# A change to a kernel

A Trainium2 kernel in raw Bass. Each change is traced through the code before it is run; then its result is given, and at the end why.

## The kernel

This version passes the check below. Parts that the changes do not touch are left out, as marked.

~~~python
import concourse.bass as bass
from concourse import mybir
from contextlib import ExitStack, contextmanager
def gps_layer_program(nc, x, src, dst, edge_weight, w_gnn, w_qkv, w_out, gamma, w_router, w_up, w_down,
                      x_out, support_table, edge_table, norm_table):
    f32, i32, u8 = mybir.dt.float32, mybir.dt.int32, mybir.dt.uint8
    ALU, ACT, AX = mybir.AluOpType, mybir.ActivationFunctionType, mybir.AxisListType
    L = 128
    N, D = x.shape
    T = 25
    P = N // T
    E = src.shape[0]
    C = E // P
    DC = D // L
    HEADS, DH = 8, 32
    HPC = L // DH
    XP = w_router.shape[1]
    H = w_up.shape[3] // 2
    HB = H // 2
    HC = -(-H // L)
    HL = H - (HC - 1) * L
    EPS = 1e-05
    SCALE = DH ** -0.5
    ROUND = 1.5 * 2.0 ** 23
    GU = 8
    GTURNS = -(-((E + T * (L - 1)) // L) // GU)
    NCH = GTURNS * GU
    NBLK = (2 * N + XP * (L - 1)) // L
    SA, SB_ = 13, 12
    SU = SA + SB_
    STURNS = C // SU
    SFIRST = 8
    ROW = 128
    QK = 4
    GB = 5
    assert STURNS * SU == C and P * T == N and P * C == E and T % GB == 0 and T % 2 and NBLK % 2 == 0
    ctx = ExitStack()
    with ctx:
        def sb(name, shape, dt=f32):
            return ctx.enter_context(nc.sbuf_tensor(name, shape, dt))
        def sem(name):
            return ctx.enter_context(nc.semaphore(name))
        acc = sb("acc", [P, T, D])
        norm_all = sb("norm", [L, T * D])
        norm = norm_all[0:P, :].rearrange("p (t d) -> p t d", d=D)
# ... lines 46 to 50 left out
        upper = sb("upper", [P, P])
        ones = sb("ones", [P, L])
        lane_row = sb("lane_row", [L, L])
        lane_no = lane_row[:, 0:P]
        chunk_tile = sb("chunk_tile", [1, NCH], i32)
        block_expert = sb("block_expert", [1, NBLK], i32)
        small = sb("small", [L, 960])
        WUP, WDN = XP * DC * 2 * H, XP * HC * D
        arena = sb("arena", [L, WUP + WDN])
        wup = arena[:, 0:WUP]
        wdn = arena[:, WUP:WUP + WDN]
        at = [0]
        def carve(cols, rows=L):
            a = at[0]
            at[0] += cols
            assert at[0] <= WUP + WDN
            return arena[0:rows, a:a + cols]
        src_i, dst_i = carve(C, P).bitcast(i32), carve(C, P).bitcast(i32)
        wgt = carve(C, P)
        tile_of = carve(C, P)
        row_of = carve(C, P)
        rank = carve(C, P)
        tmp = carve(C, P)
        tmp2 = carve(C, P)
        MW = C // 4 + 1
        masks = carve(T * MW, P).bitcast(u8)
        mask = [masks[:, b * 4 * MW:b * 4 * MW + C] for b in range(T)]
        zeros = carve(NCH * 2)
        chunk_no = carve(NCH, T)
        chunk_reached = carve(NCH, T)
        wqkvg = carve(DC * 4 * D).rearrange("p (c n) -> p c n", c=DC)
        wout_sb = carve(DC * D).rearrange("p (c n) -> p c n", c=DC)
        gamma_sb = carve(D, P)
        row_in = [carve(D, P), carve(D, P)]
        row_T = [carve(DC * P).rearrange("p (c n) -> p c n", c=DC) for _ in range(2)]
        Q = carve(T * D, P)
        K = carve(T * D, P)
        V = carve(T * DC * (L + 1), P)
        V4 = V.rearrange("p (t c n) -> p t c n", c=DC, n=L + 1)
        kmax = carve(D, P)
        kshift = carve(D, P)
        kmaxb = carve(DC * P).rearrange("p (c n) -> p c n", c=DC)
        context_sb = carve(DC * L).rearrange("p (c n) -> p c n", c=DC)
        ctxT = carve(DC * L).rearrange("p (c n) -> p c n", c=DC)
        mix_w = carve(DC * D).rearrange("p (c n) -> p c n", c=DC)
        WORK = 2 * D + DC * L + 3 * H + HC * L + 2 * D
        work = sb("work", [L, WORK])
        rec_in = work[:, 0:NCH * 2]
        gidx = work[:, NCH * 2:NCH * 3].bitcast(i32)
        edge_row = work[:, NCH * 3:NCH * 4]
        edge_target = work[:, NCH * 4:NCH * 5]
        rec = work[0:P, NCH * 5:NCH * 5 + 2 * C]
        slot_i = work[0:P, NCH * 5 + 2 * C:NCH * 5 + 3 * C].bitcast(i32)
        wat = [0]
        def wcarve(cols):
            a = wat[0]
            wat[0] += cols
            assert wat[0] <= WORK
            return work[:, a:a + cols]
        X = [wcarve(D), wcarve(D)]
        XT = wcarve(DC * L).rearrange("p (c n) -> p c n", c=DC)
        silu = wcarve(H).rearrange("p (a n) -> p a n", a=2)
        G = [wcarve(H), wcarve(H)]
        GT = wcarve(HC * L).rearrange("p (c n) -> p c n", c=HC)
        Y = [wcarve(D), wcarve(D)]
# ... lines 116 to 121 left out
        def s_carve(cols, rows=L):
            a = so[0]
            so[0] += cols
            assert so[0] <= 960
            return small[0:rows, a:a + cols]
        tile_no = s_carve(T)
        count = s_carve(T, P)
# ... lines 129 to 145 left out
        block_no = s_carve(NBLK, P)
        block_reached = s_carve(NBLK, XP)
        small_map = s_carve(2)
# ... lines 149 to 153 left out
        TX = T * XP
        rw = work[0:P, 0:7 * TX + 4 * T]
        def r3(n):
            return rw[:, n * TX:(n + 1) * TX].rearrange("p (t e) -> p t e", e=XP)
# ... lines 158 to 165 left out
        ps = ctx.enter_context(nc.psum_tensor("ps", [L, 8, 512], f32))
# ... lines 167 to 174 left out
        s_const = sem("s_const")
        s_pool = sem("s_pool")
        s_dve = sem("s_dve")
        s_act = sem("s_act")
        count_ready = sem("count_ready")
        base_ready = sem("base_ready")
        slots_ready = sem("slots_ready")
        rec_weights_ready = sem("rec_weights_ready")
        zeros_ready = sem("zeros_ready")
        scattered = [sem("scattered0"), sem("scattered1")]
        var_ready = sem("var_ready")
        std_ready = sem("std_ready")
        xn_ready = sem("xn_ready")
        xnT_psum = sem("xnT_psum")
        xnT_ready = sem("xnT_ready")
        proj_ready = sem("proj_ready")
        proj_free_act = sem("proj_free_act")
        proj_free_dve = sem("proj_free_dve")
        q_shifted = sem("q_shifted")
# ... lines 194 to 215 left out
        map_step = sem("map_step")
# ... lines 217 to 247 left out
        def apart(eng):
            eng.sem_inc(s_idle, 1)
        class Steps:
            def __init__(self, eng, s):
                self.eng, self.s, self.n = eng, s, 0
            def mark(self, ins):
                ins.then_inc(self.s, 1)
                self.n = self.n + 1
                return self.n
            def wait(self, but=0):
                self.eng.wait_ge(self.s, self.n - but)
            def link(self, ins):
                self.mark(ins)
                self.wait()
            def link_apart(self, ins):
                self.link(ins)
                apart(self.eng)
            @contextmanager
            def loop(self, start, end, per):
                base = self.n
                with self.eng.Fori(start, end) as i:
                    self.n = base + (i - start) * per
                    yield i
                self.n = base + (end - start) * per
# ... lines 272 to 277 left out
        SPLIT = P // 16 * 16
        @block.sync
        def _(sp):
            sp.dma_start(src_i, src.rearrange("(p c) -> p c", c=C)).then_inc(s_edges, 16)
            sp.dma_start(dst_i, dst.rearrange("(p c) -> p c", c=C)).then_inc(s_edges, 16)
            sp.dma_start(wgt, edge_weight.rearrange("(p c) -> p c", c=C)).then_inc(s_edges, 16)
            sp.dma_start(accf[0:SPLIT], x_rows[0:SPLIT]).then_inc(s_x, 16)
            sp.dma_start(accf[SPLIT:P], x_rows[SPLIT:P]).then_inc(s_x2, 16)
            sp.dma_start(wqkvg[:, :, 0:D], w_gnn.rearrange("(c p) n -> p c n", p=L)).then_inc(s_w, 16)
            wq = w_qkv.rearrange("(c p) n -> p c n", p=L)
            sp.dma_start(wqkvg[:, :, D:2 * D], wq[:, :, 2 * D:3 * D]).then_inc(s_w, 16)
            sp.dma_start(wqkvg[:, :, 2 * D:4 * D], wq[:, :, 0:2 * D]).then_inc(s_w, 16)
            sp.dma_start(wout_sb, w_out.rearrange("(c p) n -> p c n", p=L)).then_inc(s_w, 16)
            sp.dma_start(wr_sb, w_router.rearrange("(c p) n -> p c n", p=L)).then_inc(s_w, 16)
            sp.dma_start(gamma_sb, gamma).then_inc(s_w, 16)
            sp.wait_ge(zeros_ready, 1)
            sp.dma_start(edge_rows, zeros[:, 0:NCH * 2]).then_inc(s_zfill, 16)
            sp.dma_start(x_out[N:N + L, :], zeros[:, 0:D]).then_inc(s_zfill, 16)
            sp.wait_ge(support_ready, T)
            sp.dma_start(support_rows[0:SPLIT], normf[0:SPLIT]).then_inc(s_support_out, 16)
            sp.dma_start(support_rows[SPLIT:P], normf[SPLIT:P]).then_inc(s_support_out, 16)
            sp.wait_ge(scattered[0], 16 * SA * STURNS)
            sp.wait_ge(scattered[1], 16 * SB_ * STURNS)
            sp.dma_start(rec_in, edge_rows).then_inc(s_recs, 16)
            piece = 0
            for e in range(XP):
                for c in range(DC):
                    n = 2 * H
                    sp.wait_ge(chunk_added, QK + piece * (NCH // (3 * XP + 1)) + 1)
                    sp.dma_start(wup[:, (e * DC + c) * n:(e * DC + c + 1) * n], w_up[:, e, c, :]).then_inc(s_wup, 16)
                    piece += 1
                n = HC * D
                sp.wait_ge(chunk_added, QK + piece * (NCH // (3 * XP + 1)) + 1)
                sp.dma_start(wdn[:, e * n:(e + 1) * n], w_down[:, e, :, :].rearrange("p c n -> p (c n)"))\
                  .then_inc(s_wup, 16)
                piece += 1
            sp.wait_ge(x1_ready, 1)
            sp.dma_start(out_rows[0:SPLIT], accf[0:SPLIT]).then_inc(x1_out, 16)
            sp.dma_start(out_rows[SPLIT:P], accf[SPLIT:P]).then_inc(x1_out, 16)
            for g in range(T // GB):
                sp.wait_ge(norm_ready, GB * (g + 1))
                cols = slice(g * GB * D, (g + 1) * GB * D)
                sp.dma_start(norm_rows[0:SPLIT, cols], normf[0:SPLIT, cols]).then_inc(norm_out, 16)
                sp.dma_start(norm_rows[SPLIT:P, cols], normf[SPLIT:P, cols]).then_inc(norm_out, 16)
            sp.wait_ge(y_added, 16 * NBLK)
        @block.gpsimd
        def _(pool):
# ... lines 325 to 332 left out
            pool.affine_select(out=ident[:], in_=ident[:], compare_op=ALU.not_equal, fill=1.0, base=0,
                               pattern=[[-1, L]], channel_multiplier=1).then_inc(s_const, 1)
            pool.memset(ones[:], 1.0).then_inc(s_const, 1)
            pool.iota(chunk_no, [[1, NCH]], base=0, channel_multiplier=0,
                      allow_small_or_imprecise_dtypes=True).then_inc(s_const, 1)
# ... lines 338 to 348 left out
            pool.wait_ge(rec_weights_ready, 1)
            pool.wait_ge(slots_ready, 1)
            pool.wait_ge(s_zfill, 32)
            def scatter_half(i, h, first):
                n, at0 = (SA, 0) if h == 0 else (SB_, SA)
                if not first:
                    pool.wait_ge(scattered[h], 16 * n * i)
                steps.mark(pool.tensor_copy(stage_slot[h][:], slot_i[:, bass.ds(i * SU + at0, n)]))
                steps.mark(pool.tensor_copy(stage_rec[h][:], rec[:, bass.ds((i * SU + at0) * 2, n * 2)]))
                steps.wait()
                apart(pool)
                for c in range(n):
                    pool.indirect_dma_start(
                        out=edge_table, out_offset=bass.IndirectOffsetOnAxis(ap=stage_slot[h][:, c:c + 1], axis=0),
                        in_=stage_rec[h][:, 2 * c:2 * c + 2], in_offset=None).then_inc(scattered[h], 16)
            for h in range(2):
                scatter_half(0, h, True)
            with steps.loop(1, SFIRST, 4) as i:
                for h in range(2):
                    scatter_half(i, h, False)
            pool.wait_ge(slots_ready, 2)
            with steps.loop(SFIRST, STURNS, 4) as i:
                for h in range(2):
# ... lines 372 to 383 left out
            def take(j, k):
                steps.link_apart(pool.tensor_copy(stage_token[k][:], block_token[:, bass.ds(j, 1)]))
                pool.indirect_dma_start(
                    out=X[k], out_offset=None, in_=norm_table,
                    in_offset=bass.IndirectOffsetOnAxis(ap=stage_token[k][:], axis=0)).then_inc(x_loaded[k], 16)
            def give(j, k, first):
                if not first:
                    pool.wait_ge(y_added, 16 * j)
                pool.wait_ge(y_ready, j + 1)
                steps.link_apart(pool.tensor_copy(stage_dest[k][:], block_dest[:, bass.ds(j, 1)]))
                pool.indirect_dma_start(
                    out=x_out, out_offset=bass.IndirectOffsetOnAxis(ap=stage_dest[k][:], axis=0),
                    in_=Y[k], in_offset=None, compute_op=ALU.add).then_inc(y_added, 16)
            def turn(j, k, first, more):
                if more:
                    pool.wait_ge(xt_psum, j + 1)
                    take(j + 2, k)
                give(j, k, first)
            pool.wait_ge(blocks_ready, 1)
            pool.wait_ge(norm_out, 16 * 2 * (T // GB))
            pool.wait_ge(x1_out, 32)
            take(0, 0)
# ... lines 406 to 414 left out
        def _(act):
            steps = Steps(act, s_act)
            def copy(out, in_):
                return act.copy(out, in_)
            act.wait_ge(s_edges, 48)
            copy(rec.rearrange("p (c r) -> p c r", r=2)[:, :, 1], wgt).then_inc(rec_weights_ready, 1)
            act.sem_inc(proj_free_act, 2)
            act.wait_ge(var_ready, 1)
            act.activation(rstd, rstd, ACT.Sqrt).then_inc(std_ready, 1)
            def tile_T(bank):
                return ps[:, bank, 0:DC * P].rearrange("p (c n) -> p c n", c=DC)
            def copy_T(t, k):
                act.wait_ge(xnT_psum, 2 + t + 1)
                copy(row_T[k], tile_T(3 * k)).then_inc(xnT_ready, 1)
            def projections(t, k, more):
                if more:
                    copy_T(t + 1, 1 - k)
                act.wait_ge(proj_ready, t + 1)
                copy(normf[:, bass.ds(t * D, D)], ps[0:P, 3 * k + 1, 0:D]).then_inc(support_ready, 1)
                copy(V4[:, bass.ds(t, 1), :, 0:L], ps[0:P, 3 * k + 1, D:2 * D].rearrange("p (a c n) -> p a c n", a=1, c=DC))\
                    .then_inc(proj_free_act, 1)
                act.wait_ge(q_shifted, t + 1)
                act.activation(Q[:, bass.ds(t * D, D)], Q[:, bass.ds(t * D, D)], ACT.Exp).then_inc(q_exped, 1)
# ... lines 438 to 448 left out
            def stage_q(t, k):
                copy(row_in[k], Q[:, bass.ds(t * D, D)]).then_inc(q_staged, 1)
            def mixed(t, k):
                act.wait_ge(mix_psum, t + 1)
                act.activation(K[:, bass.ds(t * D, D)], ps[0:P, 3 * k + 1, 0:D], ACT.Copy).then_inc(mix_copied, 1)
            def attend(t, k, before, more):
                if more:
                    stage_q(t + 1, 1 - k)
                act.wait_ge(qT_psum, t + 1)
                copy(row_T[k], tile_T(3 * k)).then_inc(qT_ready, 1)
                if before:
                    mixed(t - 1, 1 - k)
# ... lines 461 to 478 left out
            def router_copy(t, k):
                act.wait_ge(rT_psum, t + 1)
                copy(rxT[:, k, :, :], ps[:, 4 + k, 0:DC * P].rearrange("p (c n) -> p c n", c=DC)).then_inc(rT_ready, 1)
# ... lines 482 to 487 left out
            def xt_copy(j):
                act.wait_ge(xt_psum, j + 1)
                copy(XT, ps[:, 4, 0:DC * L].rearrange("p (c n) -> p c n", c=DC)).then_inc(xt_ready, 1)
            def do_silu(j):
                act.wait_ge(h_ready, j + 1)
                act.activation(silu, ps[:, 0:2, 0:HB], ACT.Silu).then_inc(silu_ready, 1)
            def gt_copy(j):
                act.wait_ge(gT_psum, j + 1)
                copy(GT[:, 0:4, :], ps[:, 5, :].rearrange("p (c n) -> p c n", n=L)).then_inc(gT_act, 1)
            xt_copy(0)
            with act.Fori(0, NBLK - 1) as j:
                do_silu(j)
                xt_copy(j + 1)
                gt_copy(j)
            do_silu(NBLK - 1)
            gt_copy(NBLK - 1)
        @block.tensor
        def _(pe):
            def bucket_map(turn, nb, blocks_n, reached):
                pe.matmul(ps[0:nb, 6, 0:1], count[:, 0:nb], ones[0:P, 0:1], start=True, stop=True).then_inc(map_step, 1)
                pe.wait_ge(map_ready, 2 * turn + 1)
                pe.matmul(ps[0:nb, 7, 0:1], upper[0:nb, 0:nb], small_map[0:nb, 0:1], start=True, stop=True)\
                  .then_inc(map_step, 1)
                pe.wait_ge(map_ready, 2 * turn + 2)
                pe.matmul(ps[0:1, 6, 0:blocks_n], ones[0:nb, 0:1], reached, start=True, stop=True).then_inc(map_step, 1)
            pe.wait_ge(s_const, 10)
            pe.wait_ge(count_ready, 1)
            pe.matmul(ps[0:P, 3, 0:T], upper[:], count, start=True, stop=True)
            pe.matmul(ps[:, 3, 32:32 + T], ones[:], count, start=True, stop=True).then_inc(base_ready, 1)
            def transpose_rows(bank, rows):
                for c in range(DC):
                    mm = pe.transpose(ps[:, bank, c * P:(c + 1) * P], rows[:, c * L:(c + 1) * L], ident[0:P, 0:P])
                return mm
            pe.sem_inc(xnT_psum, 2)
            pe.wait_ge(s_w, 16 * 6)
            def transpose_x(t, k):
                pe.wait_ge(xn_ready, t + 1)
                transpose_rows(3 * k, row_in[k]).then_inc(xnT_psum, 1)
            def project(t, k, more):
                if more:
                    transpose_x(t + 1, 1 - k)
                pe.wait_ge(xnT_ready, t + 1)
                pe.wait_ge(proj_free_act, t + 1)
                pe.wait_ge(proj_free_dve, t + 1)
                for n in range(2):
                    for c in range(DC):
                        mm = pe.matmul(ps[0:P, 3 * k + 1 + n, :], row_T[k][:, c, :], wqkvg[:, c, n * 512:(n + 1) * 512],
                                       start=(c == 0), stop=(c == DC - 1))
                mm.then_inc(proj_ready, 1)
            transpose_x(0, 0)
            with pe.Fori(0, T // 2) as i:
                project(2 * i, 0, True)
                project(2 * i + 1, 1, True)
            project(T - 1, 0, False)
            pe.wait_ge(kmaxT_ready, 1)
            for c in range(DC):
                mm = pe.transpose(ps[:, 0, c * P:(c + 1) * P], kmax[:, c * L:(c + 1) * L], ident[0:P, 0:P])
            mm.then_inc(kmaxT_ready, 1)
            pe.wait_ge(kmaxb_ready, 1)
            for c in range(DC):
                mm = pe.matmul(ps[0:P, 1, c * L:(c + 1) * L], kmaxb[:, c, :], ident[:], start=True, stop=True)
            mm.then_inc(kshift_psum, 1)
            def context(t, start, stop):
                pe.wait_ge(k_exped, t + 1)
                for c in range(DC):
                    mm = pe.matmul(ps[:, 4 + c, 0:L + 1], K[:, t * D + c * L:t * D + (c + 1) * L],
                                   V[:, (t * DC + c) * (L + 1):(t * DC + c + 1) * (L + 1)], start=start, stop=stop)
                return mm
            for t in range(T):
                mm = context(t, t == 0, t == T - 1)
            mm.then_inc(ctx_ready, 1)
            pe.wait_ge(ctx_masked, 1)
            for c in range(DC):
                mm = pe.transpose(ps[:, 0, c * L:(c + 1) * L], context_sb[:, c, :], ident[:])
            mm.then_inc(ctx_ready, 1)
            pe.wait_ge(ctxT_ready, 1)
            for c in range(DC):
                mm = pe.matmul(ps[:, 1, c * D:(c + 1) * D], ctxT[:, c, :], wout_sb[:, c, :], start=True, stop=True)
            mm.then_inc(mixw_psum, 1)
            pe.wait_ge(mixw_ready, 1)
            def transpose_q(t, k):
                pe.wait_ge(q_staged, t + 1)
                transpose_rows(3 * k, row_in[k]).then_inc(qT_psum, 1)
            def mix(t, k, more):
                if more:
                    transpose_q(t + 1, 1 - k)
                pe.wait_ge(qT_ready, t + 1)
                for c in range(DC):
                    mm = pe.matmul(ps[0:P, 3 * k + 1, 0:D], row_T[k][:, c, :], mix_w[:, c, :],
                                   start=(c == 0), stop=(c == DC - 1))
                mm.then_inc(mix_psum, 1)
            transpose_q(0, 0)
            mix(0, 0, True)
            mix(1, 1, True)
            with pe.Fori(1, T // 2) as i:
                for k in range(2):
                    pe.wait_ge(mix_copied, 2 * i + k - 1)
                    mix(2 * i + k, k, True)
            pe.wait_ge(mix_copied, T - 2)
            mix(T - 1, 0, False)
            bucket_map(0, T, NCH, chunk_reached)
            pe.sem_inc(chunk_summed, GU)
            with pe.Fori(0, GTURNS) as i:
                for k in range(GU):
                    pe.wait_ge(onehot_ready, i * GU + k + 1)
                    pe.wait_ge(gathered[k], 16 * (i + 1))
                    pe.wait_ge(chunk_added, i * GU + k + 1)
                    pe.matmul(ps[0:P, k % QK, 0:D], onehot[:, k, :], gbuf[:, k, :], start=True, stop=True)\
                        .then_inc(chunk_summed, 1)
            def transpose_x1(t):
                pe.wait_ge(norm_ready, t + 1)
                transpose_rows(4 + t % 2, norm[:, t, :]).then_inc(rT_psum, 1)
            transpose_x1(0)
            for t in range(T):
                if t + 1 < T:
                    transpose_x1(t + 1)
                pe.wait_ge(rT_ready, t + 1)
                for c in range(DC):
                    mm = pe.matmul(ps[0:P, 6, t * XP:(t + 1) * XP], rxT[:, t % 2, c, :], wr_sb[:, c, :],
                                   start=(c == 0), stop=(c == DC - 1))
                mm.then_inc(logits_ready, 1)
            pe.wait_ge(pair_count_ready, 1)
            pe.matmul(ps[0:P, 7, 0:XP], upper[:], count[:, 0:XP], start=True, stop=True)
            pe.matmul(ps[:, 7, 32:32 + XP], ones[:], count[:, 0:XP], start=True, stop=True).then_inc(pair_base_ready, 1)
            bucket_map(1, XP, NBLK, block_reached)
            for k in range(2):
                pe.wait_ge(pairs_hot, k + 1)
                for t in range(T):
                    mm = pe.matmul(ps[:, 3, 0:2 * NBLK], lane_hot[k][:, t, :],
                                   block_hot[k][:, t, :, :].rearrange("p f j -> p (f j)"),
                                   start=(k == 0 and t == 0), stop=(k == 1 and t == T - 1))
            mm.then_inc(pairs_placed, 1)
            pe.wait_ge(expert_map_ready, 1)
            pe.wait_ge(s_wup, 16 * 3 * XP)
            def expert(j):
                return pe.value_load(block_expert[0:1, bass.ds(j, 1)], min_val=0, max_val=XP - 1)
            def x_transpose(j, k, turn):
                pe.wait_ge(x_loaded[k], 16 * turn)
                for c in range(DC):
                    mm = pe.transpose(ps[:, 4, c * L:(c + 1) * L], X[k][:, c * L:(c + 1) * L], ident[:])
                mm.then_inc(xt_psum, 1)
            def up(j, e):
                pe.wait_ge(xt_ready, j + 1)
                for n in range(4):
                    for c in range(DC):
                        mm = pe.matmul(ps[:, n, 0:HB], XT[:, c, :],
                                       wup[:, bass.ds(e * (DC * 2 * H) + (c * 2 * H + n * HB), HB)],
                                       start=(c == 0), stop=(c == DC - 1))
                mm.then_inc(h_ready, 1)
            def g_transpose(j, k):
                pe.wait_ge(g_ready, j + 1)
                for c in range(HC):
                    w = L if c < HC - 1 else HL
                    mm = pe.transpose(ps[0:w, 5 + c // 4, (c % 4) * L:(c % 4 + 1) * L], G[k][:, c * L:c * L + w], ident[:])
                mm.then_inc(gT_psum, 1)
            def down(j, e):
                pe.wait_ge(gT_act, j + 1)
                pe.wait_ge(gT_dve, j + 1)
                for c in range(HC):
                    w = L if c < HC - 1 else HL
                    mm = pe.matmul(ps[:, 7, 0:D], GT[0:w, c, :], wdn[0:w, bass.ds(e * (HC * D) + c * D, D)],
                                   start=(c == 0), stop=(c == HC - 1))
                mm.then_inc(y_psum, 1)
            def turn(j, k, loads, more):
                before = expert(j - 1)
                e = expert(j)
                up(j, e)
                if more:
                    x_transpose(j + 1, 1 - k, loads)
                if not isinstance(j, int) or j >= 2:
                    pe.wait_ge(y_ready, j - 1)
                down(j - 1, before)
                g_transpose(j, k)
# ... lines 661 to 673 left out
        def _(dve):
# ... lines 675 to 685 left out
            steps.link(v.tensor_scalar(tmp, src_i, 1.0 / T, -0.5 + 0.5 / T, ALU.mult, ALU.add))
            steps.link(v.tensor_scalar(row_of, tmp, ROUND, -ROUND, ALU.add, ALU.add))
            steps.link(v.scalar_tensor_tensor(tile_of, row_of, -float(T), src_i, ALU.mult, ALU.add))
            steps.mark(v.scalar_tensor_tensor(rec.rearrange("p (c r) -> p c r", r=2)[:, :, 0], dst_i, float(ROW),
                                              row_of, ALU.mult, ALU.add))
            with steps.loop(0, T // GB, GB) as g:
                for k in range(GB):
                    b = g * GB + k
                    steps.mark(v.tensor_scalar(masks[:, bass.ds(b * 4 * MW, C)], tile_of, tile_no[0:P, bass.ds(b, 1)], 0.0, ALU.is_equal,
                                               ALU.add, accum_out=count[:, bass.ds(b, 1)]))
                steps.wait()
            dve.sem_inc(count_ready, 1)
            def bucket_map(turn, nb, blocks_n, number, reached, out_i):
                dve.wait_ge(map_step, 3 * turn + 1)
                m = small_map
                steps.link(v.tensor_scalar(m[0:nb, 0:1], ps[0:nb, 6, 0:1], 1.0 / L, 0.5 - 0.5 / L, ALU.mult, ALU.add))
                steps.link(v.tensor_scalar(m[0:nb, 0:1], m[0:nb, 0:1], ROUND, -ROUND, ALU.add, ALU.add))
                dve.sem_inc(map_ready, 1)
                dve.wait_ge(map_step, 3 * turn + 2)
                steps.link(v.tensor_tensor(m[0:nb, 1:2], ps[0:nb, 7, 0:1], m[0:nb, 0:1], ALU.add))
                v.tensor_scalar(reached, number, m[0:nb, 1:2], None, ALU.is_ge).then_inc(map_ready, 1)
                dve.wait_ge(map_step, 3 * turn + 3)
                steps.link(v.tensor_scalar(out_i, ps[0:1, 6, 0:blocks_n], float(nb - 1), None, ALU.min))
            def block_counts(nb, bank):
                steps.link(v.tensor_scalar(blocks[:, 0:nb], ps[:, bank, 32:32 + nb], 1.0 / L, 0.5 - 0.5 / L,
                                           ALU.mult, ALU.add))
                steps.link(v.tensor_scalar(blocks[:, 0:nb], blocks[:, 0:nb], ROUND, -ROUND, ALU.add, ALU.add))
                steps.link(v.tensor_tensor_scan(blocks_to[:, 0:nb], blocks[:, 0:nb], blocks[:, 0:nb], 0.0,
                                                ALU.add, ALU.max))
                steps.link(v.tensor_tensor(first_slot[:, 0:nb], blocks_to[0:P, 0:nb], blocks[0:P, 0:nb], ALU.subtract))
                steps.link(v.scalar_tensor_tensor(first_slot[:, 0:nb], first_slot[:, 0:nb], float(L),
                                                  ps[0:P, bank, 0:nb], ALU.mult, ALU.add))
            dve.wait_ge(base_ready, 1)
            block_counts(T, 3)
            def slots(c0, c1):
                cols = slice(c0, c1)
                for b in range(T + 1):
                    if b < T:
                        steps.mark(v.tensor_tensor_scan(ps[0:P, 3 + b % GB, cols], mask[b][:, cols], mask[b][:, cols],
                                                        first_slot[:, b:b + 1], ALU.add, ALU.max))
                    if b > 0:
                        steps.wait(but=1 if b < T else 0)
                        counted = ps[0:P, 3 + (b - 1) % GB, :]
                        steps.mark(v.copy_predicated(rank[:, cols], mask[b - 1][:, cols], counted[:, cols]))
                        if c1 < C:
                            steps.mark(v.tensor_copy(first_slot[:, b - 1:b], counted[:, c1 - 1:c1]))
                steps.wait()
                steps.link(v.tensor_scalar(rank[:, cols], rank[:, cols], -1.0, None, ALU.add))
                steps.link(v.tensor_scalar(tmp[:, cols], rank[:, cols], 1.0 / L, -0.5 + 0.5 / L, ALU.mult, ALU.add))
                steps.link(v.tensor_scalar(tmp[:, cols], tmp[:, cols], ROUND, -ROUND, ALU.add, ALU.add))
                steps.link(v.scalar_tensor_tensor(tmp2[:, cols], tmp[:, cols], -float(L), rank[:, cols],
                                                  ALU.mult, ALU.add))
                v.scalar_tensor_tensor(slot_i[:, cols], tmp2[:, cols], float(NCH), tmp[:, cols],
                                       ALU.mult, ALU.add).then_inc(slots_ready, 1)
            slots(0, SFIRST * SU)
            slots(SFIRST * SU, C)
            dve.wait_ge(s_x, 16)
            dve.wait_ge(s_x2, 16)
            def tile_stats(t):
                return stats6[:, bass.ds(t * 6, 6)]
            def deviation(turn):
                steps.mark(v.tensor_tensor(mean, stats[:, :, 1], stats[:, :, 4], ALU.add))
                steps.mark(v.tensor_tensor(spread, stats[:, :, 1], stats[:, :, 4], ALU.subtract))
                steps.link(v.tensor_tensor(rstd, stats[:, :, 2], stats[:, :, 5], ALU.add))
                steps.mark(v.tensor_scalar(mean, mean, 0.5, None, ALU.mult))
                steps.mark(v.tensor_tensor(spread, spread, spread, ALU.mult))
                steps.link(v.tensor_scalar(rstd, rstd, 1.0 / D, EPS, ALU.mult, ALU.add))
                v.scalar_tensor_tensor(rstd, spread, 0.25, rstd, ALU.mult, ALU.add).then_inc(var_ready, 1)
                dve.wait_ge(std_ready, turn)
                steps.link(v.reciprocal(rstd, rstd))
            def acc_tile(t):
                return accf[:, bass.ds(t * D, D)]
# ... lines 758 to 762 left out
            def by_head(a):
                return a.rearrange("p (h d) -> p h d", h=HEADS)
            def normalise(t, k):
                dve.wait_ge(xnT_psum, t + 1)
                v.tensor_scalar(row_in[k], acc_tile(t), mean[:, bass.ds(t, 1)], rstd[:, bass.ds(t, 1)],
                                ALU.subtract, ALU.mult).then_inc(xn_ready, 1)
            def q_divide(t):
                dve.wait_ge(q_exped, t + 1)
                apart(dve)
                qt = by_head(Q[:, bass.ds(t * D, D)])
                steps.link(v.tensor_reduce(qsum, qt, AX.X, ALU.add))
                steps.link(v.reciprocal(qrec, qsum))
                v.tensor_tensor(qt, qt, qrec.unsqueeze(2).broadcast_to([P, HEADS, DH]), ALU.mult).then_inc(q_ready, 1)
            def use_projections(t, k, before, more):
                if more:
                    normalise(t + 1, 1 - k)
                dve.wait_ge(proj_ready, t + 1)
                q, kk = ps[0:P, 3 * k + 2, 0:D], ps[0:P, 3 * k + 2, D:2 * D]
                steps.mark(v.tensor_reduce(qmax, by_head(q), AX.X, ALU.max))
                steps.link(v.tensor_copy(K[:, bass.ds(t * D, D)], kk))
                v.tensor_tensor(by_head(Q[:, bass.ds(t * D, D)]), by_head(q),
                                qmax.unsqueeze(2).broadcast_to([P, HEADS, DH]), ALU.subtract).then_inc(q_shifted, 1)
                steps.link(v.tensor_tensor(kmax, kk, kmax, ALU.max))
                dve.sem_inc(proj_free_dve, 1)
                if before:
                    q_divide(t - 1)
# ... lines 789 to 801 left out
            with dve.Fori(0, T) as t:
                kt = K[:, bass.ds(t * D, D)]
                v.tensor_tensor(kt, kt, kshift, ALU.subtract).then_inc(k_shifted, 1)
            dve.wait_ge(ctx_ready, 1)
            for c in range(DC):
# ... lines 807 to 826 left out
            with steps.loop(0, T // GB, 2 * GB) as g:
                rows = [K[:, bass.ds((g * GB + r) * D, D)] for r in range(GB)]
                for r in range(GB):
                    t = g * GB + r
                    steps.mark(v.scalar_tensor_tensor(rows[r], rows[r], mean[:, bass.ds(t, 1)], gamma_sb,
                                                      ALU.subtract, ALU.mult))
                steps.wait()
                for r in range(GB):
                    t = g * GB + r
                    steps.mark(v.scalar_tensor_tensor(acc_tile(t), rows[r], rstd[:, bass.ds(t, 1)], acc_tile(t),
                                                      ALU.mult, ALU.add))
            steps.wait()
            bucket_map(0, T, NCH, chunk_no, chunk_reached, chunk_tile[:])
            dve.wait_ge(s_recs, 16)
            dve.wait_ge(s_support_out, 32)
            first_number = rec_in.rearrange("p (c r) -> p c r", r=2)[:, :, 0]
            steps.link(v.tensor_scalar(edge_target, first_number, 1.0 / ROW, -0.5 + 0.5 / ROW, ALU.mult, ALU.add))
            steps.link(v.tensor_scalar(edge_target, edge_target, ROUND, -ROUND, ALU.add, ALU.add))
            v.tensor_copy(gidx, edge_target).then_inc(gidx_ready, 1)
            steps.link(v.scalar_tensor_tensor(edge_row, edge_target, -float(ROW), first_number, ALU.mult, ALU.add))
            def edge_rows_of(c, k):
                v.tensor_scalar(onehot[:, k, :], lane_no, edge_row[:, bass.ds(c, 1)],
                                rec_in[:, bass.ds(c * 2 + 1, 1)], ALU.is_equal, ALU.mult).then_inc(onehot_ready, 1)
            def add_blocks(i, more):
                _, tiles = nc.values_load_multi_w_load_instructions(
                    chunk_tile[0:1, bass.ds(i * GU, GU)], engines=(mybir.EngineType.DVE,), min_val=0, max_val=T - 1)
                for k in range(GU):
                    dve.wait_ge(chunk_summed, GU + i * GU + k + 1)
                    a = accf[:, bass.ds(tiles[k] * D, D)]
                    v.tensor_tensor(a, a, ps[0:P, k % QK, 0:D], ALU.add).then_inc(chunk_added, 1)
                    if more:
                        edge_rows_of((i + 1) * GU + k, k)
                    dve.wait_ge(chunk_added, QK + i * GU + k + 1)
# ... lines 860 to 870 left out
            with dve.Fori(0, T // GB) as g:
                for r in range(GB):
                    t = g * GB + r
                    v.tensor_scalar(normf[:, bass.ds(t * D, D)], acc_tile(t), mean[:, bass.ds(t, 1)],
                                    rstd[:, bass.ds(t, 1)], ALU.subtract, ALU.mult).then_inc(norm_ready, 1)
            dve.wait_ge(logits_ready, T)
            lg = ps[0:P, 6, 0:TX].rearrange("p (t e) -> p t e", e=XP)
            def over_experts(a):
                return a.unsqueeze(2).broadcast_to([P, T, XP])
            def over_tiles(a):
                return a.unsqueeze(1).broadcast_to([P, T, XP])
            steps.link(v.tensor_reduce(r1[0], lg, AX.X, ALU.max))
            v.tensor_tensor(probs, lg, over_experts(r1[0]), ALU.subtract).then_inc(var_ready, 1)
            dve.wait_ge(std_ready, 4)
            steps.link(v.tensor_reduce(r1[0], probs, AX.X, ALU.add))
            steps.link(v.reciprocal(r1[1], r1[0]))
            steps.link(v.tensor_tensor(probs, probs, over_experts(r1[1]), ALU.mult))
            def pick(mine, top):
                steps.link(v.tensor_reduce(top, probs, AX.X, ALU.max))
                steps.link(v.tensor_tensor(key, probs, over_experts(top), ALU.is_equal))
                steps.link(v.tensor_tensor(key, key, over_tiles(expert_rev[:]), ALU.mult))
                steps.link(v.tensor_reduce(r1[0], key, AX.X, ALU.max))
                steps.link(v.tensor_tensor(mine, key, over_experts(r1[0]), ALU.is_equal))
# ... lines 894 to 902 left out
            steps.link(v.tensor_tensor(both, first, second, ALU.add))
            for e in range(XP):
                steps.mark(v.tensor_tensor_scan(cum[:, :, e], both[:, :, e], both[:, :, e], 0.0, ALU.add, ALU.max))
            steps.wait()
            v.tensor_copy(count[:, 0:XP], cum[:, T - 1, :]).then_inc(pair_count_ready, 1)
            dve.wait_ge(pair_base_ready, 1)
            block_counts(XP, 7)
            steps.link(v.tensor_scalar(first_slot[:, 0:XP], first_slot[:, 0:XP], -1.0, None, ALU.add))
            steps.link(v.tensor_tensor(place, cum, over_tiles(first_slot[:, 0:XP]), ALU.add))
            bucket_map(1, XP, NBLK, block_no[0:XP], block_reached, block_expert[:])
            dve.sem_inc(expert_map_ready, 1)
            dve.wait_ge(norm_out, 16 * 2 * (T // GB))
            dve.wait_ge(x1_out, 32)
            slot, pair_block = r1[0], r1[1]
            for k, mine in enumerate((first, second)):
                steps.link(v.tensor_tensor(key, mine, place, ALU.mult))
                steps.link(v.tensor_reduce(slot, key, AX.X, ALU.add))
                steps.link(v.tensor_scalar(pair_block, slot, 1.0 / L, -0.5 + 0.5 / L, ALU.mult, ALU.add))
                steps.link(v.tensor_scalar(pair_block, pair_block, ROUND, -ROUND, ALU.add, ALU.add))
                steps.mark(v.scalar_tensor_tensor(slot, pair_block, -float(L), slot, ALU.mult, ALU.add))
                steps.link(v.tensor_tensor(block_hot[k][:, :, 0, :], block_no.unsqueeze(1).broadcast_to([P, T, NBLK]),
                                           pair_block.unsqueeze(2).broadcast_to([P, T, NBLK]), ALU.is_equal))
# ... lines 925 to 939 left out
            def gated(j, k):
                dve.wait_ge(silu_ready, j + 1)
                v.tensor_tensor(G[k].rearrange("p (a n) -> p a n", a=2), ps[:, 2:4, 0:HB], silu, ALU.mult)\
                 .then_inc(g_ready, 1)
            def gt_copy(j):
                dve.wait_ge(gT_psum, j + 1)
                v.tensor_copy(GT[:, 4, :], ps[:, 6, 0:L])
                v.tensor_copy(GT[0:HL, 5, :], ps[0:HL, 6, L:2 * L]).then_inc(gT_dve, 1)
            def y_copy(j, k, first):
                dve.wait_ge(y_psum, j + 1)
                if not first:
                    dve.wait_ge(y_added, 16 * (j - 1))
                v.tensor_scalar(Y[k], ps[:, 7, 0:D], block_gate[:, bass.ds(j, 1)], None, ALU.mult)\
                 .then_inc(y_ready, 1)
            def turn(j, k, first):
                gated(j, k)
                y_copy(j - 1, 1 - k, first)
                gt_copy(j)
# ... lines 958 to 966 left out
def kernel(x, src, dst, edge_weight, L0_gnn_W, L0_mix_Wqkv, L0_mix_Wout, L0_mix_gamma,
# ... lines 968 to 972 left out
    L = 128
    N, D = x.shape
    E = src.shape[0]
    XP, H, _ = L0_ffn_w1.shape
    HC = -(-H // L)
    T = 25
# ... lines 979 to 992 left out
    for name, a in ins.items():
        a = np.ascontiguousarray(a)
        arrays[f"in_{name}"] = a
        args.append(nc.dram_tensor(f"in_{name}", a.shape, _mybir.dt.from_np(a.dtype), kind="ExternalInput").ap())
    args.append(nc.dram_tensor("x_out", (N + L, D), f32, kind="ExternalOutput").ap())
    chunks = -(-((E + T * (L - 1)) // L) // 8) * 8
    args.append(nc.dram_tensor("support_table", (N, D), f32, kind="Internal").ap())
    args.append(nc.dram_tensor("edge_table", (L * chunks, 2), f32, kind="Internal").ap())
    args.append(nc.dram_tensor("norm_table", (N, D), f32, kind="Internal").ap())
# ... lines 1002 to 1005 left out
~~~

## The check

Each version is built for the chip and then run in the instruction-level simulator with its race detector on. The run must end, and the outputs must be finite and agree with the reference within bounds. A version can fail by a data race, a semaphore race, a deadlock, NaN or inf, wrong values, a read of memory that it has not written, or a refusal by the build. The simulator fills memory that was never written with NaN and refuses most reads of bytes that still belong to an earlier tile.

## Change 1, to the kernel above

~~~diff
--- before.py
+++ after.py
@@ -4,6 +4,7 @@
 def gps_layer_program(nc, x, src, dst, edge_weight, w_gnn, w_qkv, w_out, gamma, w_router, w_up, w_down,
                       x_out, support_table, edge_table, norm_table):
     f32, i32, u8 = mybir.dt.float32, mybir.dt.int32, mybir.dt.uint8
+    f16, bf16 = mybir.dt.float16, mybir.dt.bfloat16
     ALU, ACT, AX = mybir.AluOpType, mybir.ActivationFunctionType, mybir.AxisListType
     L = 128
     N, D = x.shape
@@ -28,12 +29,15 @@
     NBLK = (2 * N + XP * (L - 1)) // L
     SA, SB_ = 13, 12
     SU = SA + SB_
-    STURNS = C // SU
+    HK = 4
+    PEC = T * HK
+    STURNS = (C - PEC) // SU
     SFIRST = 8
+    LOW = 2048.0
     ROW = 128
     QK = 4
     GB = 5
-    assert STURNS * SU == C and P * T == N and P * C == E and T % GB == 0 and T % 2 and NBLK % 2 == 0
+    assert STURNS * SU + PEC == C and P * T == N and P * C == E and T % GB == 0 and T % 2 and NBLK % 2 == 0
     ctx = ExitStack()
     with ctx:
         def sb(name, shape, dt=f32):
@@ -76,7 +80,12 @@
         masks = carve(T * MW, P).bitcast(u8)
         mask = [masks[:, b * 4 * MW:b * 4 * MW + C] for b in range(T)]
         zeros = carve(NCH * 2)
-        chunk_no = carve(NCH, T)
+        chunk_no = carve(NCH, P)
+        chunk_no16 = carve(NCH // 2, P).bitcast(f16)
+        lane16 = carve(L // 2, P).bitcast(f16)
+        zero16 = carve(L // 2, P).bitcast(f16)
+        parts = carve(5 * PEC, P).rearrange("p (n c) -> p n c", c=PEC)
+        part16 = carve(PEC // 2, P).bitcast(bf16)
         chunk_reached = carve(NCH, T)
         wqkvg = carve(DC * 4 * D).rearrange("p (c n) -> p c n", c=DC)
         wout_sb = carve(DC * D).rearrange("p (c n) -> p c n", c=DC)
@@ -99,6 +108,10 @@
         gidx = work[:, NCH * 2:NCH * 3].bitcast(i32)
         edge_row = work[:, NCH * 3:NCH * 4]
         edge_target = work[:, NCH * 4:NCH * 5]
+        hot_row = work[0:P, 0:HK * 4 * L // 2].bitcast(bf16).rearrange("p (k n q) -> p k n q", n=4, q=L)
+        hot_row_low = work[0:P, HK * 2 * L:HK * 2 * L + HK * L // 2].bitcast(f16).rearrange("p (k q) -> p k q", q=L)
+        hot_chunk = work[0:P, HK * 5 * L // 2:HK * (5 * L + NCH) // 2].bitcast(f16)\
+            .rearrange("p (k c) -> p k c", c=NCH)
         rec = work[0:P, NCH * 5:NCH * 5 + 2 * C]
         slot_i = work[0:P, NCH * 5 + 2 * C:NCH * 5 + 3 * C].bitcast(i32)
         wat = [0]
@@ -181,6 +194,9 @@
         slots_ready = sem("slots_ready")
         rec_weights_ready = sem("rec_weights_ready")
         zeros_ready = sem("zeros_ready")
+        edge_hot = sem("edge_hot")
+        edges_placed = sem("edges_placed")
+        edge_psum_ready = sem("edge_psum_ready")
         scattered = [sem("scattered0"), sem("scattered1")]
         var_ready = sem("var_ready")
         std_ready = sem("std_ready")
@@ -298,6 +314,7 @@
             sp.dma_start(support_rows[SPLIT:P], normf[SPLIT:P]).then_inc(s_support_out, 16)
             sp.wait_ge(scattered[0], 16 * SA * STURNS)
             sp.wait_ge(scattered[1], 16 * SB_ * STURNS)
+            sp.wait_ge(edge_psum_ready, 1)
             sp.dma_start(rec_in, edge_rows).then_inc(s_recs, 16)
             piece = 0
             for e in range(XP):
@@ -503,13 +520,13 @@
             gt_copy(NBLK - 1)
         @block.tensor
         def _(pe):
-            def bucket_map(turn, nb, blocks_n, reached):
-                pe.matmul(ps[0:nb, 6, 0:1], count[:, 0:nb], ones[0:P, 0:1], start=True, stop=True).then_inc(map_step, 1)
+            def bucket_map(turn, nb, blocks_n, reached, b0, b1):
+                pe.matmul(ps[0:nb, b0, 0:1], count[:, 0:nb], ones[0:P, 0:1], start=True, stop=True).then_inc(map_step, 1)
                 pe.wait_ge(map_ready, 2 * turn + 1)
-                pe.matmul(ps[0:nb, 7, 0:1], upper[0:nb, 0:nb], small_map[0:nb, 0:1], start=True, stop=True)\
+                pe.matmul(ps[0:nb, b1, 0:1], upper[0:nb, 0:nb], small_map[0:nb, 0:1], start=True, stop=True)\
                   .then_inc(map_step, 1)
                 pe.wait_ge(map_ready, 2 * turn + 2)
-                pe.matmul(ps[0:1, 6, 0:blocks_n], ones[0:nb, 0:1], reached, start=True, stop=True).then_inc(map_step, 1)
+                pe.matmul(ps[0:1, b0, 0:blocks_n], ones[0:nb, 0:1], reached, start=True, stop=True).then_inc(map_step, 1)
             pe.wait_ge(s_const, 10)
             pe.wait_ge(count_ready, 1)
             pe.matmul(ps[0:P, 3, 0:T], upper[:], count, start=True, stop=True)
@@ -534,11 +551,28 @@
                         mm = pe.matmul(ps[0:P, 3 * k + 1 + n, :], row_T[k][:, c, :], wqkvg[:, c, n * 512:(n + 1) * 512],
                                        start=(c == 0), stop=(c == DC - 1))
                 mm.then_inc(proj_ready, 1)
+                place_edges(t)
+            def place_edges(t):
+                for k in range(HK):
+                    pe.wait_ge(edge_hot, (t * HK + k + 1) * 6)
+                    for n in range(3):
+                        pe.matmul(ps[:, 6, 0:NCH], hot_row[:, k, n, :], hot_chunk[:, k, :], start=False, stop=False)
+                    pe.matmul(ps[:, 7, 0:NCH], hot_row[:, k, 3, :], hot_chunk[:, k, :], start=False, stop=False)
+                    pe.matmul(ps[:, 7, 0:NCH], hot_row_low[:, k, :], hot_chunk[:, k, :], start=False, stop=False)\
+                        .then_inc(edges_placed, 1)
+            def place_nothing(start):
+                for bank in (6, 7):
+                    mm = pe.matmul(ps[:, bank, 0:NCH], zero16, chunk_no16, start=start, stop=not start)
+                return mm
+            pe.sem_inc(edges_placed, HK)
+            pe.wait_ge(slots_ready, 2)
+            place_nothing(True)
             transpose_x(0, 0)
             with pe.Fori(0, T // 2) as i:
                 project(2 * i, 0, True)
                 project(2 * i + 1, 1, True)
             project(T - 1, 0, False)
+            place_nothing(False).then_inc(edge_psum_ready, 1)
             pe.wait_ge(kmaxT_ready, 1)
             for c in range(DC):
                 mm = pe.transpose(ps[:, 0, c * P:(c + 1) * P], kmax[:, c * L:(c + 1) * L], ident[0:P, 0:P])
@@ -585,7 +619,7 @@
                     mix(2 * i + k, k, True)
             pe.wait_ge(mix_copied, T - 2)
             mix(T - 1, 0, False)
-            bucket_map(0, T, NCH, chunk_reached)
+            bucket_map(0, T, NCH, chunk_reached, 2, 5)
             pe.sem_inc(chunk_summed, GU)
             with pe.Fori(0, GTURNS) as i:
                 for k in range(GU):
@@ -609,7 +643,7 @@
             pe.wait_ge(pair_count_ready, 1)
             pe.matmul(ps[0:P, 7, 0:XP], upper[:], count[:, 0:XP], start=True, stop=True)
             pe.matmul(ps[:, 7, 32:32 + XP], ones[:], count[:, 0:XP], start=True, stop=True).then_inc(pair_base_ready, 1)
-            bucket_map(1, XP, NBLK, block_reached)
+            bucket_map(1, XP, NBLK, block_reached, 6, 7)
             for k in range(2):
                 pe.wait_ge(pairs_hot, k + 1)
                 for t in range(T):
@@ -695,17 +729,17 @@
                                                ALU.add, accum_out=count[:, bass.ds(b, 1)]))
                 steps.wait()
             dve.sem_inc(count_ready, 1)
-            def bucket_map(turn, nb, blocks_n, number, reached, out_i):
+            def bucket_map(turn, nb, blocks_n, number, reached, out_i, b0, b1):
                 dve.wait_ge(map_step, 3 * turn + 1)
                 m = small_map
-                steps.link(v.tensor_scalar(m[0:nb, 0:1], ps[0:nb, 6, 0:1], 1.0 / L, 0.5 - 0.5 / L, ALU.mult, ALU.add))
+                steps.link(v.tensor_scalar(m[0:nb, 0:1], ps[0:nb, b0, 0:1], 1.0 / L, 0.5 - 0.5 / L, ALU.mult, ALU.add))
                 steps.link(v.tensor_scalar(m[0:nb, 0:1], m[0:nb, 0:1], ROUND, -ROUND, ALU.add, ALU.add))
                 dve.sem_inc(map_ready, 1)
                 dve.wait_ge(map_step, 3 * turn + 2)
-                steps.link(v.tensor_tensor(m[0:nb, 1:2], ps[0:nb, 7, 0:1], m[0:nb, 0:1], ALU.add))
+                steps.link(v.tensor_tensor(m[0:nb, 1:2], ps[0:nb, b1, 0:1], m[0:nb, 0:1], ALU.add))
                 v.tensor_scalar(reached, number, m[0:nb, 1:2], None, ALU.is_ge).then_inc(map_ready, 1)
                 dve.wait_ge(map_step, 3 * turn + 3)
-                steps.link(v.tensor_scalar(out_i, ps[0:1, 6, 0:blocks_n], float(nb - 1), None, ALU.min))
+                steps.link(v.tensor_scalar(out_i, ps[0:1, b0, 0:blocks_n], float(nb - 1), None, ALU.min))
             def block_counts(nb, bank):
                 steps.link(v.tensor_scalar(blocks[:, 0:nb], ps[:, bank, 32:32 + nb], 1.0 / L, 0.5 - 0.5 / L,
                                            ALU.mult, ALU.add))
@@ -739,6 +773,22 @@
                                        ALU.mult, ALU.add).then_inc(slots_ready, 1)
             slots(0, SFIRST * SU)
             slots(SFIRST * SU, C)
+            steps.mark(v.tensor_copy(chunk_no16, chunk_no))
+            steps.mark(v.tensor_copy(lane16, lane_row[0:P]))
+            steps.mark(v.memset(zero16, 0.0))
+            rest = wgt[:, C - PEC:C]
+            for n in range(3):
+                steps.link(v.tensor_copy(part16, rest))
+                steps.link(v.tensor_copy(parts[:, n, :], part16))
+                if n < 2:
+                    left = row_of[:, n * PEC:(n + 1) * PEC]
+                    steps.link(v.tensor_tensor(left, rest, parts[:, n, :], ALU.subtract))
+                    rest = left
+            number = rec.rearrange("p (c r) -> p c r", r=2)[:, C - PEC:C, 0]
+            steps.link(v.tensor_scalar(parts[:, 3, :], number, 1.0 / LOW, -0.5 + 0.5 / LOW, ALU.mult, ALU.add))
+            steps.link(v.tensor_scalar(parts[:, 3, :], parts[:, 3, :], ROUND, -ROUND, ALU.add, ALU.add))
+            steps.link(v.tensor_scalar(parts[:, 3, :], parts[:, 3, :], LOW, None, ALU.mult))
+            steps.link(v.tensor_tensor(parts[:, 4, :], number, parts[:, 3, :], ALU.subtract))
             dve.wait_ge(s_x, 16)
             dve.wait_ge(s_x2, 16)
             def tile_stats(t):
@@ -773,9 +823,20 @@
                 steps.link(v.tensor_reduce(qsum, qt, AX.X, ALU.add))
                 steps.link(v.reciprocal(qrec, qsum))
                 v.tensor_tensor(qt, qt, qrec.unsqueeze(2).broadcast_to([P, HEADS, DH]), ALU.mult).then_inc(q_ready, 1)
+            def hot_edges(t):
+                for k in range(HK):
+                    dve.wait_ge(edges_placed, t * HK + k + 1)
+                    c, row = t * HK + k, tmp2[:, bass.ds(C - PEC + t * HK + k, 1)]
+                    v.tensor_scalar(hot_chunk[:, k, :], chunk_no16, tmp[:, bass.ds(C - PEC + c, 1)], None,
+                                    ALU.is_equal).then_inc(edge_hot, 1)
+                    for n in range(5):
+                        out = hot_row[:, k, n, :] if n < 4 else hot_row_low[:, k, :]
+                        v.tensor_scalar(out, lane16, row, parts[:, n, bass.ds(c, 1)], ALU.is_equal, ALU.mult)\
+                            .then_inc(edge_hot, 1)
             def use_projections(t, k, before, more):
                 if more:
                     normalise(t + 1, 1 - k)
+                hot_edges(t)
                 dve.wait_ge(proj_ready, t + 1)
                 q, kk = ps[0:P, 3 * k + 2, 0:D], ps[0:P, 3 * k + 2, D:2 * D]
                 steps.mark(v.tensor_reduce(qmax, by_head(q), AX.X, ALU.max))
@@ -836,10 +897,14 @@
                     steps.mark(v.scalar_tensor_tensor(acc_tile(t), rows[r], rstd[:, bass.ds(t, 1)], acc_tile(t),
                                                       ALU.mult, ALU.add))
             steps.wait()
-            bucket_map(0, T, NCH, chunk_no, chunk_reached, chunk_tile[:])
+            bucket_map(0, T, NCH, chunk_no[0:T], chunk_reached, chunk_tile[:], 2, 5)
             dve.wait_ge(s_recs, 16)
             dve.wait_ge(s_support_out, 32)
-            first_number = rec_in.rearrange("p (c r) -> p c r", r=2)[:, :, 0]
+            dve.wait_ge(edge_psum_ready, 1)
+            both_numbers = rec_in.rearrange("p (c r) -> p c r", r=2)
+            first_number = both_numbers[:, :, 0]
+            steps.mark(v.tensor_tensor(both_numbers[:, :, 1], both_numbers[:, :, 1], ps[:, 6, 0:NCH], ALU.add))
+            steps.link(v.tensor_tensor(first_number, first_number, ps[:, 7, 0:NCH], ALU.add))
             steps.link(v.tensor_scalar(edge_target, first_number, 1.0 / ROW, -0.5 + 0.5 / ROW, ALU.mult, ALU.add))
             steps.link(v.tensor_scalar(edge_target, edge_target, ROUND, -ROUND, ALU.add, ALU.add))
             v.tensor_copy(gidx, edge_target).then_inc(gidx_ready, 1)
@@ -909,7 +974,7 @@
             block_counts(XP, 7)
             steps.link(v.tensor_scalar(first_slot[:, 0:XP], first_slot[:, 0:XP], -1.0, None, ALU.add))
             steps.link(v.tensor_tensor(place, cum, over_tiles(first_slot[:, 0:XP]), ALU.add))
-            bucket_map(1, XP, NBLK, block_no[0:XP], block_reached, block_expert[:])
+            bucket_map(1, XP, NBLK, block_no[0:XP], block_reached, block_expert[:], 6, 7)
             dve.sem_inc(expert_map_ready, 1)
             dve.wait_ge(norm_out, 16 * 2 * (T // GB))
             dve.wait_ge(x1_out, 32)
~~~

### Trace

1. The hunks, in order.
- Dtypes `f16`, `bf16` are added.
- `HK = 4`, `PEC = T * HK = 100`; `STURNS` becomes `(C - 100) // 25`; the assert follows.
- In the arena, `chunk_no` widens from T to P partitions, and `chunk_no16`, `lane16`, `zero16`, `parts`, `part16` are carved.
- `hot_row`, `hot_row_low`, `hot_chunk` are views of `work`.
- Semaphores `edge_hot`, `edges_placed`, `edge_psum_ready` are new.
- SP waits for `edge_psum_ready` before loading `rec_in`.
- `bucket_map` takes its banks as arguments on PE and DVE: 2 and 5 for turn 0, 6 and 7 for turn 1.
- PE gains `place_edges`, `place_nothing`, a seed of `edges_placed`, a wait on `slots_ready`, and a closing increment.
- After `slots`, DVE prepares the 16-bit copies and the split weights and numbers.
- DVE gains `hot_edges(t)` in `use_projections`.
- DVE adds banks 6 and 7 into `rec_in`.

2. Scatter counts. Each of STURNS turns issues 13 and 12 scatters, 16 apiece. SP waits for `16 * SA * STURNS` and `16 * SB_ * STURNS`, built from the same constant. The last 100 columns are left to PE; their slots keep the zeros stored from `zeros` before scattering. The loop from `SFIRST` = 8 needs C of at least 325 to have a turn; the shapes are not printed.

3. The `work` views in 4-byte columns. `hot_row` is 4*4*128 halves = 1024 columns, 0 to 1024. `hot_row_low` is 256, up to 1280. `hot_chunk` is 2*NCH, ending at 1280 + 2*NCH. `rec` begins at 5*NCH, so they stay apart only when NCH is at least 427. NCH depends on E, which is left out. This place stays undecided and carries no weight. `rec_in` at column 0 is overwritten by the DMA behind `sp.wait_ge(edge_psum_ready, 1)`, raised by PE's last placement matmul; matmuls complete in program order by the Trainium skill's TensorE page, so that reuse is ordered.

4. Handshake between `hot_edges` and `place_edges`. PE seeds `edges_placed` with 4. At t=0, k=0..3, DVE waits for 1..4 and passes. It raises `edge_hot` by 1+5 = 6 per k, and PE waits for 6, 12, 18, 24. At t=1, k=0, DVE waits for 5, which is the first placement. At t=12, k=0, DVE waits for 49 = 4 + 45 placements, and the 45th is t=11, k=0. At t=24, k=3, PE waits for 600 and DVE supplied 100*6. The buffer for k is therefore reused only after its reader finished.

5. Is there a cycle? PE places edges of t after `proj_ready` of t. DVE runs `hot_edges(t)` before waiting for that `proj_ready`, and needs only placements of t-1. Those need `edge_hot` of t-1, raised earlier by DVE. No cycle appears in the printed lines.

6. Values. The number is `dst * 128 + row`. `parts` 3 is a multiple of 2048, whose quotient fits 8 significant bits while N is at most 4096, hence exact in bf16. `parts` 4 lies in 0..2047, exact in fp16. Chunk numbers up to 512 are exact in fp16. The weight is cut into three bf16 parts, and the residuals are stored in `row_of[:, 0:100]` and `[100:200]`; `row_of` was last read for `rec`, before later waits. The arithmetic holds.

7. Accumulation in banks 6 and 7. `place_nothing(True)` uses `start=True` with a 128-column output, so it clears the bits of the whole bank on all quadrants and then sets them over 0:NCH. Later matmuls with `start=False` add. Other matmuls between, for projections, use banks 0 to 2 and 3 to 5. Turn-0 `bucket_map` moved to banks 2 and 5, so it does not disturb 6 and 7. Before this, DVE's scans in `slots` use bank `3 + b % GB`, that is 3 to 7. PE's `pe.wait_ge(slots_ready, 2)` clears those: `slots` runs twice, each ends in one increment, and the last instruction follows `steps.wait()` and links on all scans and copies. The bank handover closes.

8. Does that same wait cover the operands of `place_nothing`? The matmul is `pe.matmul(ps[:, bank, 0:NCH], zero16, chunk_no16, start=start, ...)`. The writers are on DVE:
`slots(SFIRST * SU, C)`
`steps.mark(v.tensor_copy(chunk_no16, chunk_no))`
`steps.mark(v.tensor_copy(lane16, lane_row[0:P]))`
`steps.mark(v.memset(zero16, 0.0))`
`slots_ready` reaches 2 on completion of the last instruction inside `slots(SFIRST * SU, C)`, which precedes all three. Those three raise only `s_dve`, through `steps.mark`.

9. Could another wait on PE order them? Before `place_nothing(True)` the PE stream has `s_const` 10, `count_ready` 1, `s_w` 96 and `slots_ready` 2. `count_ready` is raised before the slots. `s_const` appears on Pool's setup instructions, partly left out, and `s_w` is raised by weight DMAs. None follows the DVE writes. `edge_hot`, which would follow them, is first waited for in `place_edges(0)`, after `place_nothing(True)`. `transpose_x(0, 0)` waits for `xn_ready` only after it as well.

10. The effect. With `slots_ready` at 2, PE may start reading `zero16` and `chunk_no16` while DVE is still at its first copy; `zero16` is the third instruction. Engines are independent and synchronise only through semaphores, as the Trainium skill's architecture page states. The write of `zero16` and the read by the matmul are unordered on every schedule. If PE reads early, `zero16` and `chunk_no16` are also bytes not yet written; that is a consequence of the same missing order.

11. Remaining places. `chunk_no` on P partitions is filled whole by the Pool `iota`; `chunk_no[0:T]` feeds turn 0 correctly. The second `place_nothing(False)` runs after `edge_hot` waits, so its operands are settled by then. The DVE addition into `rec_in` waits for `s_recs` and `edge_psum_ready`, and the addition reads one PSUM input each. Mixed bf16 and fp16 matmul operands: the Trainium skill does not say.

12. Weighing. The certain fault is the unordered pair on `zero16` and `chunk_no16`, PE read against DVE write, met at the first `place_nothing(True)`. It precedes any result and the undecided overlap of step 3. A report as an unwritten read is the lesser possibility. The forecast is a data race.

Verdict before the run: it fails with a data race (chance of passing: 5 in 100).

### Result

The version failed with a data race.

~~~text
RaceCondition: Single-core race (core 0)
READ(arena) without proper synchronization with prior op WRITE(arena) which is DVE instruction #174, but this READ is only synchronized with DVE instructions through #173.
Prior Instruction I-2686 : DVE TensorCopy out=[dt.float16@arena_set+14790:[[68224, 125], [1, 440]]] in=[dt.float32@arena_set+6955:[[34112, 125], [1, 440]]]  update:S[s_dve]++1
Current Instruction I-971 :  PE Matmult wait:S[slots_ready]>=2 out=[dt.float32@ps_set+3072:[[4096, 128], [1, 440]]] in=[dt.float16@arena_set+14790:[[68224, 125], [1, 440]], dt.float16@arena_set+15358:[[68224, 125], [1, 128]]] start_tensor_calc=True stop_tensor_calc=False tile_size=(128, 128) tile_position=(0, 0) 
~~~

## Trying a fix

Step 8 found it: the write is DVE #174, the copy into `chunk_no16` (440 columns); PE's I-971 waits only for `slots_ready` >= 2, covering #173. The repair must also cover `zero16`. `xn_ready` 1 follows all three writes, so `transpose_x(0, 0)` goes first.

~~~diff
--- before.py
+++ after.py
@@ -567,6 +567,6 @@
             pe.sem_inc(edges_placed, HK)
             pe.wait_ge(slots_ready, 2)
+            transpose_x(0, 0)
             place_nothing(True)
-            transpose_x(0, 0)
             with pe.Fori(0, T // 2) as i:
                 project(2 * i, 0, True)
~~~

`transpose_x(0, 0)` waits for `xn_ready` 1, which DVE raises after linked steps that follow both copies and the memset. The seed of 2 in `xnT_psum` lets that first normalisation run, so no cycle arises, and bank 0 is apart from 6 and 7. No count changes. With NCH 440, `hot_chunk` ends at 2160, before `rec` at 2200. Mixed 16-bit operands and left-out users of `work` remain the risk; a pass is likely. Chance of passing: 83 in 100.

The patched version passed the check.

The pass confirms that `xn_ready` 1 orders the three DVE writes before `place_nothing(True)`; the patched version was not run on a chip. The patch cures the fault with a wait that PE had to meet anyway, and keeps `slots_ready` 2 for the banks. It gives up the overlap of the two zero matmuls with DVE's preparation and statistics. An increment after the first `steps.link` behind the memset would order less. The first normalisation call is in left-out lines, but its definition stands after the preparation.

## Why change 1 failed

The deciding rule is that engines are ordered only through semaphores, from the Trainium skill's architecture page. Before the change PE had no read of these operands, and its first reads of DVE's rows stood behind `xn_ready`. A chip is exposed too: PE may multiply stale bytes into banks 6 and 7, whose sums go into `rec_in` (not run on a chip).

The trace in hindsight. Steps 8 and 9 decided the case and hold. Step 7 says "with a 128-column output", which is true only of the array columns: the message shows 128 partitions of 440 columns, and the conclusion that all quadrants are cleared stands. The printed 440 for NCH settles step 3: `hot_chunk` ends at 1280 + 880 = 2160, below `rec` at 5 * 440 = 2200. Step 4's counts of 49 and 600 recount correctly. Step 9 leaned on partly omitted `s_const` lines, and the message bears it out. The mixed bf16 and fp16 operands of step 11 pass the check in the patched version.

To carry over. When a new consumer on another engine reuses an existing semaphore, check that this increment, or another wait that the consumer meets before its read, comes after the completed writes of every operand it reads, and not only after the last use of the memory it takes over.
